# A change to a kernel

A Trainium2 kernel in raw Bass. Each change is traced through the code before it is run; then its result is given, and at the end why.

## The inputs

From the reference program:

~~~python
kernel_name = 'mk_recurrent_d2_jaxref_r8_15bdc5'
~~~

The reference program's inputs, by name, type and shape:

~~~text
L0_attn_x: float32 [2, 1024, 256]
L0_attn_time_maa_x: float32 [1, 1, 256]
L0_attn_time_maa_w: float32 [1, 1, 256]
L0_attn_time_maa_k: float32 [1, 1, 256]
L0_attn_time_maa_v: float32 [1, 1, 256]
L0_attn_time_maa_r: float32 [1, 1, 256]
L0_attn_time_maa_g: float32 [1, 1, 256]
L0_attn_time_maa_w1: float32 [256, 160]
L0_attn_time_maa_w2: float32 [5, 32, 256]
L0_attn_time_decay: float32 [1, 1, 256]
L0_attn_time_decay_w1: float32 [256, 64]
L0_attn_time_decay_w2: float32 [64, 256]
L0_attn_time_faaaa: float32 [4, 64]
L0_attn_W_r: float32 [256, 256]
L0_attn_W_k: float32 [256, 256]
L0_attn_W_v: float32 [256, 256]
L0_attn_W_g: float32 [256, 256]
L0_attn_W_o: float32 [256, 256]
L0_attn_ln_gamma: float32 [256]
L0_attn_ln_beta: float32 [256]
L0_ffn_w_gate: float32 [256, 1024]
L0_ffn_w_up: float32 [256, 1024]
L0_ffn_w_down: float32 [1024, 256]
L1_attn_w_in: float32 [1024, 256]
L1_attn_w_param: float32 [1032, 256]
L1_attn_w_out: float32 [256, 512]
L1_ffn_w_gate: float32 [1024, 256]
L1_ffn_w_up: float32 [1024, 256]
L1_ffn_w_down: float32 [256, 1024]
~~~

## The kernel

This version passes the check below. Parts that the changes do not touch are left out, as marked.

~~~python
from contextlib import ExitStack
import concourse.bass as bass
from concourse import mybir
F32 = mybir.dt.float32
BF16 = mybir.dt.bfloat16
I8 = mybir.dt.int8
ALU = mybir.AluOpType
ACT = mybir.ActivationFunctionType
AX = mybir.AxisListType
P = 128
TOKENS, BATCH, C = 2048, 2, 256
T = 256
NT = TOKENS // T
NQ = T // P
CH = C // P
HEADS, HD = 4, 64
DMIX, NMIX, DDEC = 32, 5, 64
HID = 1024
# ... lines 19 to 28 left out
VEC = {n: i for i, n in enumerate(["maa_x", "maa_w", "maa_k", "maa_v", "maa_r", "maa_g", "decay", "bonus", "gamma", "beta"])}
FEAT = {"w": 0, "k": 1, "v": 2, "r": 3, "g": 4}
FILLS = [["xT", "mix_w", "dw", "k", "L0", "k0T", "p3g", "F0"],
         ["p0g", "mix_k", "p1g", "mix_g", "L1", "kv", "p3u", "yT"],
         ["p0u", "mix_r", "p1u", "r", "g", "p2g", "Y0", "s0"],
         ["a", "mix_v", "w", "v", "p2u", "Y1"],
         ["xT1", "csum", "C1", "bt0", "sc1", "ys1", "n1u", "n3u"],
         ["dt", "B0", "res0", "bt1", "sc3", "n0g", "n2g", "s1"],
         ["X0", "B1", "res1", "sc0", "st", "n0u", "n2u", "F1"],
         ["X1", "C0", "csT", "sc2", "ys0", "n1g", "n3g"]]
BANKS = len(FILLS)
RING = BANKS // 2
BANK = {n: b for b, names in enumerate(FILLS) for n in names}
NTH = {n: i + 1 for names in FILLS for i, n in enumerate(names)}
PER = [len(names) for names in FILLS]
LAST_FILLS = ["xT1", "dt", "X0", "X1", "csum", "B0", "B1", "C0", "C1", "n0g", "n0u", "n1g", "n1u", "res0", "res1",
# ... lines 45 to 54 stand in the diff
class Tile:
    def __init__(self, reg, off=0, first=False, last=False):
        self.reg, self.off, self.first, self.last = reg, off, first, last
    def count(self, per, n):
        return n + per * self.off if self.reg is None else self.reg * per + (n + per * self.off)
    def place(self, name):
        if self.last:
            i = LAST_FILLS.index(name)
            return i % BANKS, FILLED_BEFORE[i % BANKS] + i // BANKS + 1
        if self.first:
            return FIRST[name]
        b = BANK[name]
        return b, self.count(PER[b], NTH[name] + EXTRA[b])
    def at(self):
        return self.off if self.reg is None else self.reg + self.off
    def next(self):
        return Tile(self.reg, self.off + 1)
def build_block(nc, A):
    with ExitStack() as ctx:
        def sb(name, shape, dt=F32):
            return ctx.enter_context(nc.sbuf_tensor(name, shape, dt))
        def sem(name):
            return ctx.enter_context(nc.semaphore(name))
        W = {n: sb("sb_" + n, list(A[n].shape)) for n in A
             if n not in ("x", "out", "cs_dram", "x_dram", "w_mix2b", "w_dec2")}
        low = sb("sb_mix2b_dec2", [P, C])
        W["w_mix2b"], W["w_dec2"] = low[0:DMIX, :], low[DDEC:P, :]
        vec = W["vecs"]
# ... lines 83 to 85 left out
        before = sb("before", [P, P])
        head_reset = sb("head_reset", [P, NQ * SH])
        keep = sb("keep", [P, NT + 1])
        half_neg = sb("half_neg", [P, 8])
# ... lines 90 to 112 left out
        head_var = sb("head_var", [P, NQ * HEADS])
# ... lines 114 to 131 left out
        to_end = sb("to_end", [P, NQ * SCH])
        chunk_dec = sb("chunk_dec", [P, SCH])
        sp = [sb(f"sp{i}", [P, NQ * SH]) for i in range(4)]
        S1 = sb("S1", [P, SCH, SD])
        gate = sb("gate", [P, SH // 2, T])
        thB = [sb(f"thB{i}", [P, 512]) for i in range(2)]
        thFB = sb("thFB", [P, NQ * C])
        hidB = sb("hidB", [P, 8, T])
        Xnat = gate[:, :, :].rearrange("p a b -> p (a b)").rearrange("p (q n) -> p q n", q=NQ)
        Brow, Xrow = (hidB[:, 4 * i:4 * i + 4, :].rearrange("p a b -> p (a b)").rearrange(
            "p (q c d) -> p q c d", q=NQ, c=SCH) for i in range(2))
        xn1 = habs[:, 0:2, :]
        psum = ctx.enter_context(nc.psum_tensor("psum", [P, BANKS, 512], F32))
        def ps(t, name):
            return psum[:, t.place(name)[0], :]
# ... lines 147 to 153 stand in the diff
        pool_step = sem("pool_step")
        act_step = sem("act_step")
        dve_step = sem("dve_step")
        passed = sem("passed")
        carry_ready = sem("carry_ready")
        xn_ready = sem("xn_ready")
        xn1_ready = sem("xn1_ready")
        xxx_ready = sem("xxx_ready")
        a_ready = sem("a_ready")
        mix_ready = sem("mix_ready")
        g_tanh = sem("g_tanh")
        lev_ready = sem("lev_ready")
        lev_done = sem("lev_done")
        lev_taken = sem("lev_taken")
        sums_ready = sem("sums_ready")
# ... lines 169 to 220 left out
        def wait_freed(eng, t, name):
            b, n = t.place(name)
            eng.wait_ge(freed[b], n + 1)
        def free(ins, t, name):
            ins.then_inc(freed[t.place(name)[0]], 1)
        def flat(t):
            return t[:, :, :].rearrange("p a b -> p (a b)")
        def block_decay(s):
            return dec[:, BLOCKS[s]:BLOCKS[s] + CH * T // s]
        cs_dram, x_dram = A["cs_dram"], A["x_dram"]
        def rounds(eng, one):
            one(Tile(None, 0, first=True), None)
            with eng.Fori(1, NT) as it:
                one(Tile(it), Tile(it, -1))
            one(None, Tile(None, NT - 1, last=True))
        @block.sync
        def _(sp_):
            def load(names, group):
# ... lines 239 to 244 stand in the diff
                sp_.wait_ge(s, value)
                sp_.sem_inc(passed, 1)
            def one(a, b, last=False):
                if a:
                    wait(xn_ready, a.count(1, 1))
                    sp_.dma_start(X[:, :, :], tokens("x", a.at() * T if last else a.next().at() * T)).then_inc(x_loaded, 16)
                    wait(x1_saved, a.count(1, 1))
                    if b:
                        wait(xn1_ready, b.count(1, 1))
                    sp_.dma_start(x1[:, :, :], tokens("x", a.at() * T)).then_inc(x1_loaded, 16)
                if b:
                    wait_freed(sp_, b, "X1")
                    sp_.sem_inc(passed, 1)
                    wait(X_rows, b.count(16, 16))
                    sp_.dma_start(x_dram.rearrange("(q p n) -> p q n", q=NQ, p=P), Xnat).then_inc(X_stored, 16)
                    wait_freed(sp_, b, "csum")
                    sp_.sem_inc(passed, 1)
                    wait(cs_loaded, b.count(64, 16))
                    sp_.dma_start(cs_dram.rearrange("(q p h) -> p q h", q=NQ, p=P), cs_nat[:, :, :]).then_inc(cs_stored, 16)
                    wait(cs_stored, b.count(16, 32))
                    sp_.dma_start(cs16[:, :], cs_dram.rearrange("(c p) -> c p", p=P)).then_inc(cs_loaded, 16)
                    sp_.dma_start(flat(cs_row), cs_dram.partition_broadcast(P)).then_inc(cs_loaded, 16)
                    n = SEQ_T * SH
                    for q in range(NQ):
                        sp_.dma_start(cs_half[64 * q:64 * q + 64, :],
                                      cs_dram[q * n:(q + 1) * n].partition_broadcast(64)).then_inc(cs_loaded, 16)
                    wait(X_stored, b.count(16, 32))
                    sp_.dma_start(Xrow.rearrange("p q c d -> p (q c) d"),
                                  x_dram.rearrange("(c p d) -> p c d", p=P, d=SD)).then_inc(X_rows, 16)
                    wait(out_ready, b.count(1, 2))
                    sp_.dma_start(tokens("out", b.at() * T), thFB[:, :].rearrange("p (q c) -> p q c", q=NQ)).then_inc(
                        out_stored, 16)
            for s in (X_rows, X_stored, cs_stored, cs_loaded, out_stored):
                sp_.sem_inc(s, 16)
            for s in (x1_saved, out_ready):
# ... lines 280 to 288 stand in the diff
            one(Tile(None, 0, first=True), None)
            with sp_.Fori(1, NT - 1) as it:
                one(Tile(it), Tile(it, -1))
            one(Tile(None, NT - 1), Tile(None, NT - 2), last=True)
            one(None, Tile(None, NT - 1, last=True))
            sp_.wait_ge(out_stored, 16 * (NT + 1))
        @block.gpsimd
        def _(pool):
            steps = Steps(pool, pool_step)
            def did(ins):
                steps.did(ins)
                steps.after()
            g = nc.gpsimd
            did(g.memset(ident[:, :], 0.0))
            did(g.affine_select(out=ident[:, :], in_=ident[:, :], compare_op=ALU.not_equal, fill=1.0, base=0,
                                pattern=[[-1, P]], channel_multiplier=1))
            did(g.memset(half_neg[:, :], -0.5))
            g.memset(rstd[:, :], 1.0).then_inc(const_ready, 1)
            def rsqrt(count, out=rstd, var=var_eps, n=NQ):
                pool.wait_ge(var_ready, count)
                g.tensor_tensor(out[:, :], var[:, :], half_neg[:, 0:n], ALU.pow).then_inc(rstd_ready, 1)
            pool.wait_ge(const_ready, 2)
# ... lines 311 to 336 left out
            def one(a, b):
                if b:
                    pool.wait_ge(cs_loaded, b.count(64, 80))
                    pool.sem_inc(passed, 1)
                    g.affine_select(out=cs_row[:, :, :], in_=cs_row[:, :, :], compare_op=ALU.is_ge, fill=NEG, base=0,
                                    pattern=[[0, NQ * SCH], [1, P]], channel_multiplier=-1).then_inc(cs_masked, 1)
                if a:
                    rsqrt(a.count(3, 2))
                if b:
                    pool.wait_ge(cs_half_exp, b.count(1, 1))
                    wait_freed(pool, b, "C1")
                    g.tensor_tensor(cs_half[:, :], cs_half[:, :], BC[:, 1, :, :].rearrange("p t h -> p (t h)"),
                                    ALU.mult).then_inc(Cdec_ready, 1)
                if a:
                    rsqrt(a.count(3, 3), head_rstd, head_var, NQ * HEADS)
                    rsqrt(a.count(3, 4))
                steps.restart()
            rounds(pool, one)
        @block.scalar
        def _(act):
            steps = Steps(act, act_step)
            a_ = nc.scalar
            def ffn_tanh(t, name, buf, ready, made=None):
# ... lines 360 to 362 left out
                a_.activation(buf[:, :], ps(t, name + "g")[:, :], ACT.Tanh, scale=0.5).then_inc(ready, 1)
            def ffn_abs(t, n):
                wait_freed(act, t, f"p{n}u")
                if n >= 2:
                    act.wait_ge(beats_ready, t.count(1, 1))
                i = 2 * (n % 2)
                a_.activation(habs[:, i:i + 2, :], hid[:, 2 * n:2 * n + 2, :], ACT.Abs).then_inc(abs_ready, 1)
            def copy(t, dst, name, parts):
                wait_filled(act, t, name)
                free(a_.activation(dst, ps(t, name)[:, :].rearrange("p (h t) -> p h t", h=parts), ACT.Identity), t, name)
            def bc(t, name, which, pair):
                wait_filled(act, t, name)
                src = ps(t, name)[:, :].rearrange("p (m s t) -> p m s t", m=2, s=NQ)
                for par in range(2):
                    for s in range(NQ):
                        cols = BC[64 * s:64 * s + 64, which, :, :].rearrange("p t (m e) -> p e m t", e=2)
                        ins = a_.activation(cols[:, par, 2 * pair:2 * pair + 2, :],
                                            src[64 * par:64 * par + 64, :, s, :], ACT.Identity)
                free(ins, t, name)
            def x_copy(t, q):
                act.wait_ge(X_stored, t.count(16, 16))
                wait_filled(act, t, f"X{q}")
                free(a_.activation(Xnat[:, q, :], ps(t, f"X{q}")[:, :], ACT.Identity), t, f"X{q}")
            def xnT_copy(t):
                wait_filled(act, t, "xT")
                free(a_.activation(xnT[:, :, 1:T + 1], ps(t, "xT")[:, :].rearrange("p (h t) -> p h t", h=CH),
                                   ACT.Identity), t, "xT")
            def one(a, b):
                def res_tanhs(n):
                    wait_filled(act, b, f"res{n}")
                    a_.activation(gate[:, 2 * n:2 * n + 2, :].rearrange("p a b -> p (a b)"), ps(b, f"res{n}")[:, :],
                                  ACT.Tanh, scale=0.5).then_inc(res_tanh, 1)
                def L_exps(s):
                    act.wait_ge(cs_masked, b.count(1, 1))
                    for n in range(s * SCH, (s + 1) * SCH):
                        ins = a_.activation(cs_row[:, n, :], cs_row[:, n, :], ACT.Exp, bias=cs_col[:, n:n + 1])
                    ins.then_inc(L_exp, 1)
                def rank_tanh():
                    wait_filled(act, a, "a")
                    a_.activation(aT[:, :], ps(a, "a")[:, 0:T], ACT.Tanh).then_inc(a_ready, 1)
                    free(a_.activation(aT4, ps(a, "a")[0:DMIX, T:2 * T], ACT.Tanh), a, "a")
                def x1_kept():
                    act.wait_ge(x1_ready, b.count(1, 1))
                    act.wait_ge(out_ready, b.count(1, 1))
                    a_.activation(flat(x1_prev), flat(x1), ACT.Identity).then_inc(x1_saved, 1)
                def softplus():
                    wait_filled(act, b, "dt")
                    steps.did(a_.activation(sp[0][:, :], ps(b, "dt")[:, 0:NQ * SH], ACT.Abs))
                    steps.after()
                    steps.did(a_.activation(sp[1][:, :], sp[0][:, :], ACT.Exp, scale=-1.0))
                    steps.after()
                    a_.activation(sp[2][:, :], sp[1][:, :], ACT.Ln, bias=1.0).then_inc(soft_ready, 1)
                def decay_tanh():
                    wait_filled(act, a, "dw")
                    free(a_.activation(decT, ps(a, "dw")[DDEC:P, 0:T], ACT.Tanh), a, "dw")
                def decay_exp():
                    wait_filled(act, a, "w")
                    for h in range(CH):
                        ins = a_.activation(dec[:, h * T:(h + 1) * T], ps(a, "w")[:, h * T:(h + 1) * T], ACT.Exp,
                                            bias=vec[:, 2 * VEC["decay"] + h:2 * VEC["decay"] + h + 1])
                    free(ins, a, "w")
                def block_decays():
                    act.wait_ge(sums_ready, a.count(1, 1))
                    a_.activation(dec[:, :], dec[:, :], ACT.Exp, scale=-1.0).then_inc(dec_ready, 1)
                def receptances():
                    wait_filled(act, a, "r")
                    a_.activation(flat(rT), ps(a, "r")[:, :], ACT.Identity)
                    for h in range(CH):
                        u0 = 2 * VEC["bonus"] + h
                        ins = a_.activation(rU[:, h, :], ps(a, "r")[:, h * T:(h + 1) * T], ACT.Identity,
                                            scale=vec[:, u0:u0 + 1])
                    free(ins, a, "r")
                def gate_tanh():
                    wait_filled(act, a, "g")
                    a_.activation(flat(gT), ps(a, "g")[:, :], ACT.Tanh, scale=0.5).then_inc(g_tanh, 1)
                def sums_exp():
                    act.wait_ge(cs_loaded, b.count(64, 80))
                    steps.did(a_.activation(chunk_dec[:, :], cs_half[:, :].rearrange("p (c w) -> p c w", w=P)[:, :, P - 1],
                                            ACT.Exp))
                    steps.after()
                    a_.activation(cs_half[:, :], cs_half[:, :], ACT.Exp).then_inc(cs_half_exp, 1)
                def others():
                    wait_filled(act, a, "L0")
                    wait_filled(act, a, "L1")
                    for e in range(2):
                        free(a_.activation(other[:, e, :, :].rearrange("p g x -> p (g x)"), lev_pair[0:64, e, 0:CH * NQ * 64],
                                           ACT.Identity), a, f"L{e}")
                def end_exp():
                    act.wait_ge(end_arg, b.count(1, 1))
                    a_.activation(to_end[:, :], to_end[:, :], ACT.Exp).then_inc(to_end_ready, 1)
                def squares():
                    act.wait_ge(yc_ready, a.count(1, 1))
                    a_.activation(flat(ysq), flat(yc), ACT.Square).then_inc(ysq_ready, 1)
                def ffn_tanh_0():
                    wait_filled(act, a, "F0")
                    a_.activation(thF[:, :], ps(a, "F0")[:, :], ACT.Tanh, scale=0.25).then_inc(thF_ready, 1)
                def out_scaled():
                    wait_filled(act, a, "yT")
                    for h in range(CH):
                        g0, b0 = 2 * VEC["gamma"] + h, 2 * VEC["beta"] + h
                        ins = a_.activation(ynT[:, h, :], ps(a, "yT")[:, h * T:(h + 1) * T], ACT.Identity,
                                            scale=vec[:, g0:g0 + 1], bias=vec[:, b0:b0 + 1])
                    free(ins, a, "yT")
# ... lines 466 to 468 left out
                def ffn_tanh_1():
                    act.wait_ge(out_stored, b.count(16, 16))
                    wait_filled(act, b, "F1")
                    a_.activation(thFB[:, :], ps(b, "F1")[:, :], ACT.Tanh, scale=0.25).then_inc(thFB_ready, 1)
                if a and b:
# ... lines 474 to 479 left out
                    ffn_abs(a, 0)
# ... lines 481 to 485 left out
                    ffn_abs(a, 1)
                    block_decays()
                    receptances()
# ... lines 489 to 493 left out
                    gate_tanh()
# ... lines 495 to 505 left out
                    copy(a, y[:, :, :], "Y0", NQ)
                    ffn_abs(a, 2)
                    ffn_abs(a, 3)
                    ffn_tanh(b, "n0", thB[0], thB_ready)
                    squares()
                    ffn_tanh(b, "n1", thB[1], thB_ready)
                    ffn_tanh_0()
                    out_scaled()
                    ffn_tanh(b, "n2", thB[0], thB_ready, "n0")
                    ffn_tanh(b, "n3", thB[1], thB_ready, "n1")
                    next_copied()
                    ffn_tanh_1()
                elif a:
                    rank_tanh()
                    ffn_tanh(a, "p0", th[0], th_ready)
                    decay_tanh()
                    ffn_tanh(a, "p1", th[1], th_ready)
                    ffn_abs(a, 0)
                    decay_exp()
                    copy(a, kT[:, :, :], "k", CH)
                    block_decays()
# ... lines 527 to 539 stand in the diff
                    out_scaled()
                    next_copied()
                else:
                    copy(b, xn1T[:, :, :], "xT1", CH)
                    x1_kept()
                    softplus()
                    x_copy(b, 0)
                    x_copy(b, 1)
                    bc(b, "B0", 0, 0)
                    bc(b, "B1", 0, 1)
                    bc(b, "C0", 1, 0)
                    bc(b, "C1", 1, 1)
                    ffn_tanh(b, "n0", thB[0], thB_ready)
                    ffn_tanh(b, "n1", thB[1], thB_ready)
                    act.wait_ge(X_stored, b.count(16, 32))
                    res_tanhs(0)
                    res_tanhs(1)
                    sums_exp()
                    end_exp()
                    L_exps(0)
                    L_exps(1)
                    ffn_tanh(b, "n2", thB[0], thB_ready, "n0")
# ... lines 562 to 569 stand in the diff
        def _(dve):
            steps = Steps(dve, dve_step)
            did, after = steps.did, steps.after
            d = nc.vector
            for t in (flat(xnT), own[:, :, :, :].rearrange("p a b c -> p (a b c)"), S[:, :, :, :].rearrange("p a b c -> p (a b c)")):
                did(d.memset(t, 0.0))
            for t in (head_reset[:, :], keep[:, :]):
                did(d.memset(t, 1.0))
            after()
            for t in (head_reset[:, :].rearrange("p (a b) -> p a b", b=SH)[:, :, 0:1],
                      keep[:, 0:NT].rearrange("p (a b) -> p a b", b=NT // BATCH)[:, :, 0:1]):
                did(d.memset(t, 0.0))
            after()
            dve.sem_inc(const_ready, 1)
            def norm_stats(src):
# ... lines 585 to 600 left out
            dve.wait_ge(const_ready, 2)
# ... lines 602 to 604 left out
            dve.wait_ge(loads["vecs"], 16)
# ... lines 606 to 616 left out
            def hidden_p(t, n):
                hidden(t, f"p{n}", n, th[n % 2], th_ready, hid)
            def hidden_n(t, n):
                hidden(t, f"n{n}", n, thB[n % 2], thB_ready, hid if t.last else hidB)
            def mix_scaled(t, f):
                wait_filled(dve, t, "mix_" + f)
                for h in range(CH):
                    ins = d.scalar_tensor_tensor(out=mixed[f][:, h, :], in0=ps(t, "mix_" + f)[:, h * T:(h + 1) * T],
                                                 scalar=vcol("maa_" + f, h), in1=dxT[:, h, :],
                                                 op0=ALU.add, op1=ALU.mult)
                    if h == 0:
                        did(ins)
                free(ins, t, "mix_" + f)
            def mix_add(t, f):
                wait_freed(dve, t, "mix_" + f)
                d.tensor_tensor(mixed[f][:, :, :], mixed[f][:, :, :], xnT[:, :, 1:T + 1],
                                ALU.add).then_inc(mix_ready, 1)
# ... lines 634 to 658 left out
            def level_step(t, n):
                dve.wait_ge(lev_done, t.count(6, n + 1))
                if n == 0:
                    dve.sem_inc(passed, 1)
                    taken = did(d.copy_predicated(own[:, :, :, :].rearrange("p e g x -> p e (g x)"),
                                                  same[:, :].rearrange("p (e x) -> p e x", e=2), lev_pair[:, :, 0:256]))
                for ins in level_update(t, LEVELS[n]):
                    did(ins)
                if n == 0:
                    after(taken)
                level_take(n, 256 if n == 0 else 0).then_inc(lev_ready, 1)
            def last_update(t):
                wait_filled(dve, t, "L0")
                wait_filled(dve, t, "L1")
# ... lines 673 to 675 left out
            def sparse_compare(t, m, i):
                if i == 0:
                    dve.wait_ge(abs_ready, t.count(4, 2 * m + 2))
                first, count = (0, 3, 5)[i], 3 - i
                did(d.tensor_tensor(beats[:, first:first + count, :], habs[:, i:i + 1, :].to_broadcast([P, count, T]),
# ... lines 681 to 686 left out
            def sparse_sums():
                did(d.tensor_tensor(wins[:, 0:2, :], b3[:, :, 0, :], b3[:, :, 1, :], ALU.add))
                did(d.tensor_tensor(wins[:, 2:4, :], beats[:, 1:3, :], beats[:, 3:5, :], ALU.add))
# ... lines 690 to 694 left out
            def sparse_count():
                sparse_sums()
# ... lines 697 to 706 left out
            def differences(t):
                wait_freed(dve, t, "xT")
# ... lines 709 to 716 left out
            def one(a, b):
# ... lines 718 to 724 left out
                def next_stats():
                    dve.wait_ge(x_loaded, a.count(16, 32))
                    norm_stats(X)
# ... lines 728 to 731 left out
                def gate_0():
                    dve.wait_ge(g_tanh, a.count(1, 1))
                    free(d.scalar_tensor_tensor(out=flat(gT), in0=flat(gT), scalar=1.0, in1=ps(a, "g")[:, :],
                                                op0=ALU.add, op1=ALU.mult), a, "g")
                def states_0():
                    wait_filled(dve, a, "kv")
                    kv = ps(a, "kv")[:, :].rearrange("p (q h c) -> p q h c", q=NQ, h=CH)
                    for q in range(NQ):
                        if q:
                            after()
                        for h in range(CH):
                            whole = BLOCKS[128] + h * NQ + q
                            for par in range(2):
                                r, cols = slice(64 * par, 64 * par + 64), slice(64 * par, 64 * par + 64)
                                ins = d.scalar_tensor_tensor(out=S[r, q + 1, h, cols], in0=S[r, q, h, cols],
                                                             scalar=dec[r, whole:whole + 1], in1=kv[r, q, h, cols],
# ... lines 748 to 750 left out
                    free(ins, a, "kv")
                y3, yc3, ysq3 = (flat(t).rearrange("p (n d) -> p n d", d=HD) for t in (y, yc, ysq))
                def centred():
                    wait_freed(dve, a, "Y0")
                    wait_filled(dve, a, "Y1")
                    free(d.tensor_tensor(flat(y), flat(y), ps(a, "Y1"), ALU.add), a, "Y1")
                    wait_freed(dve, a, "Y1")
# ... lines 758 to 763 left out
                def variances():
# ... lines 765 to 767 left out
                    d.tensor_scalar(head_var[:, :], gsum[:, :], 1.0 / HD, GN_EPS, ALU.mult, ALU.add).then_inc(var_ready, 1)
# ... lines 769 to 776 left out
                def out_gated():
                    wait_freed(dve, a, "yT")
                    d.tensor_tensor(flat(ygT), flat(ynT), flat(gT), ALU.mult).then_inc(yg_ready, 1)
                def residual_0():
                    wait_filled(dve, a, "s0")
                    wait_freed(dve, a, "F0")
                    free(d.tensor_tensor(thF[:, :], thF[:, :], ps(a, "s0")[:, :], ALU.mult), a, "s0")
                    wait_freed(dve, a, "s0")
# ... lines 785 to 858 left out
                if a and b:
                    state_kept()
                    hidden_p(a, 0)
                    mix_scaled(a, "w")
                    mix_add(a, "w")
                    mix_scaled(a, "k")
                    prefixes()
                    mix_scaled(a, "r")
                    mix_add(a, "k")
                    mix_scaled(a, "v")
                    mix_add(a, "r")
                    hidden_p(a, 1)
                    sums()
                    mix_add(a, "v")
                    decay_sums(a)
                    mix_scaled(a, "g")
                    mix_add(a, "g")
                    dve.wait_ge(dec_ready, a.count(1, 1))
                    level_step(a, 0)
                    next_stats()
                    level_step(a, 1)
                    sparse_compare(a, 0, 0)
                    level_step(a, 2)
                    sparse_compare(a, 0, 1)
                    sparse_compare(a, 0, 2)
                    level_step(a, 3)
                    sparse_sums()
                    level_step(a, 4)
                    sparse_rest()
                    level_step(a, 5)
                    gate_0()
# ... lines 890 to 894 left out
                    hidden_p(a, 2)
# ... lines 896 to 898 left out
                    hidden_p(a, 3)
# ... lines 900 to 903 left out
                    gated_1()
                    sparse_select(1)
                    centred()
                    hidden_n(b, 0)
                    variances()
                    hidden_n(b, 1)
                    out_normed()
                    next_normed()
                    ffn_gate_0()
                    out_gated()
                    hidden_n(b, 2)
                    residual_0()
                    hidden_n(b, 3)
                    normed_1()
                    differences(a.next())
# ... lines 919 to 937 stand in the diff
                    sparse_compare(a, 0, 0)
                    level_step(a, 1)
# ... lines 940 to 961 stand in the diff
                    ffn_gate_0()
                    out_gated()
                    residual_0()
                    differences(a.next())
                    normed_1()
                else:
                    prefixes()
                    sums()
                    hidden_n(b, 0)
                    hidden_n(b, 1)
                    res_gate(0)
                    res_gate(1)
                    end_args()
                    B_decayed()
                    decayed_scores(0)
# ... lines 977 to 983 left out
            differences(Tile(None, 0, first=True))
            rounds(dve, one)
        @block.tensor
        def _(pe):
# ... lines 988 to 1004 left out
            def packed(n, width):
                return lambda h, c, w: W[n][:, h * width + c:h * width + c + w]
            def halves_of(t):
                return lambda h: t[:, h, :]
            def hidden_pair(t, name, w, pair, x):
                weights_first(t, name, packed(w, HID), CH, [2 * pair * P, (2 * pair + 1) * P], x)
            def project_p(t, n, suffix):
                hidden_pair(t, f"p{n}{suffix}", {"g": "f_gate", "u": "f_up"}[suffix], n, lambda h: xnT[:, h, 1:T + 1])
            def ffn_p(t, n):
                project_p(t, n, "g")
                project_p(t, n, "u")
# ... lines 1016 to 1018 left out
            def ffn_down(t, name, w, units):
                project(t, name, [(q * C, P, [units[:, m, q * P:(q + 1) * P] for m in range(8)],
                                   [W[w][:, m * C:(m + 1) * C] for m in range(8)]) for q in range(NQ)])
# ... lines 1022 to 1031 left out
            def mix_four(t):
                for f in "wkrv":
                    open_bank(t, "mix_" + f)
                for h in range(CH):
                    for f in "wkrv":
                        r = slice(32 * FEAT[f], 32 * FEAT[f] + 32)
                        ins = t_.matmul(ps(t, "mix_" + f)[:, h * T:(h + 1) * T], W["w_mix2a"][r, h * P:(h + 1) * P],
# ... lines 1039 to 1041 left out
            def mix_g(t):
                project(t, "mix_g", [(h * T, P, [W["w_mix2b"][:, h * P:(h + 1) * P]], [aT4]) for h in range(CH)])
            def proj(t, f):
                i = "rkvgo".index(f)
                weights_first(t, f, lambda h, c, w: W["w_rkvgo"][:, i * 2 * C + h * C + c:i * 2 * C + h * C + c + w],
# ... lines 1047 to 1058 left out
            def level_first(t):
                open_bank(t, "L0")
                open_bank(t, "L1")
# ... lines 1062 to 1079 left out
            def y_products(t):
                open_bank(t, "Y0")
                open_bank(t, "Y1")
                for q in range(NQ):
                    for h in range(CH):
                        n = q * C + h * P
                        t_.matmul(ps(t, "Y1")[:, n:n + P], rT[:, h, q * P:(q + 1) * P], S[:, q, h, :],
                                  start=(n == 0), stop=False, skip_group_check=True)
                lo, hi = slice(0, 64), slice(64, P)
                for q in range(NQ):
                    for hd in range(HEADS):
                        e, g, c = hd % 2, (hd // 2) * NQ + q, slice(hd * HD, hd * HD + HD)
                        out = slice(q * C + hd * HD, q * C + hd * HD + HD)
                        t_.matmul(ps(t, "Y0")[lo, out], own[lo, e, g, :], v[lo, q, c], start=True, stop=True,
                                  skip_group_check=True)
                        last_1 = t_.matmul(ps(t, "Y1")[hi, out], own[hi, e, g, :], v[hi, q, c], start=False, stop=True,
                                           skip_group_check=True)
                        last_0 = t_.matmul(ps(t, "Y0")[hi, out], other[:, e, g, :], v[lo, q, c], start=True, stop=True,
                                           skip_group_check=True)
                close_bank(last_0, t, "Y0")
                close_bank(last_1, t, "Y1")
            def tokens_first(w, width, q, col):
                return (col, P, [xn1T[:, h, q * P:(q + 1) * P] for h in range(CH)],
                        [W[w][:, h * width:(h + 1) * width] for h in range(CH)])
# ... lines 1104 to 1137 left out
                            cd = cs_half[r, c * P:(c + 1) * P].rearrange("p (n e) -> p e n", e=2)
                            ins[s] = t_.matmul(y_out(t, s, c, par), S1[r, c, :], cd[:, par, :], start=False, stop=True,
                                               skip_group_check=True)
                for s in range(NQ):
                    close_bank(ins[s], t, f"ys{s}")
            def loaded(first, group, count):
                if first:
                    pe.wait_ge(loads[group], 16 * count)
            def one(a, b):
                first_a, first_b = not b, a and b and (a.reg is not None)
                def rank_mix():
                    pe.wait_ge(xxx_ready, a.count(1, 1))
                    loaded(first_a, "mix", 3)
                    w1 = packed("w_mix1", NMIX * DMIX)
                    project(a, "a", [(0, P, [w1(h, 0, P) for h in range(CH)], [xxxT[:, h, :] for h in range(CH)]),
# ... lines 1153 to 1159 stand in the diff
                    mix_four(a)
                def decay_in():
                    loaded(first_a, "proj", 3)
                    pe.wait_ge(mix_ready, a.count(5, 1))
                    project(a, "dw", [(0, DDEC, [W["w_dec1"][:, h * DDEC:(h + 1) * DDEC] for h in range(CH)],
                                       [mixed["w"][:, h, :] for h in range(CH)])], first_row=DDEC)
                def decay_out():
                    wait_freed(pe, a, "dw")
                    project(a, "w", [(h * T, P, [W["w_dec2"][:, h * P:(h + 1) * P]], [decT]) for h in range(CH)])
# ... lines 1169 to 1177 stand in the diff
                    pe.wait_ge(mix_ready, a.count(5, 4))
                    project(a, "v", [(q * C, P, [mixed["v"][:, h, q * P:(q + 1) * P] for h in range(CH)],
                                      [W["w_rkvgo"][:, 4 * C + h * C:4 * C + (h + 1) * C] for h in range(CH)])
                                     for q in range(NQ)])
                def gate_in():
                    pe.wait_ge(mix_ready, a.count(5, 5))
                    proj(a, "g")
                def first_levels():
                    wait_freed(pe, a, "k")
                    wait_freed(pe, a, "r")
                    level_first(a)
                def keys_turned():
                    pe.wait_ge(k0_ready, a.count(1, 1))
                    open_bank(a, "k0T")
                    for q in range(NQ):
# ... lines 1193 to 1196 left out
                def chunk_states():
# ... lines 1198 to 1200 left out
                    project(a, "kv", [(q * C + h * P, P, [k0n[:, q, h * P:(h + 1) * P]], [v[:, q, h * P:(h + 1) * P]])
                                      for q in range(NQ) for h in range(CH)])
                def outputs():
                    wait_freed(pe, a, "kv")
                    wait_freed(pe, a, "L0")
                    wait_freed(pe, a, "L1")
                    pe.wait_ge(q0_ready, a.count(1, 1))
                    y_products(a)
                def down_0():
                    loaded(first_a, "down0", 1)
                    pe.wait_ge(sparse_ready, a.count(2, 2))
                    ffn_down(a, "F0", "f_down", hid)
                def out_turned():
                    pe.wait_ge(yn_ready, a.count(1, 1))
                    transposes(a, "yT", y)
                def out_0():
                    pe.wait_ge(yg_ready, a.count(1, 1))
                    project(a, "s0", [(q * C, P, [ygT[:, h, q * P:(q + 1) * P] for h in range(CH)],
                                       [W["w_rkvgo"][:, 8 * C + h * C:8 * C + (h + 1) * C] for h in range(CH)])
                                      for q in range(NQ)])
                def next_turned():
                    pe.wait_ge(xn_ready, a.count(1, 2))
                    transposes(a.next(), "xT", xn)
# ... lines 1224 to 1226 left out
                def steps_and_X0():
                    loaded(first_b, "ssd", 6)
# ... lines 1229 to 1271 left out
                def across():
# ... lines 1273 to 1276 left out
                    loaded(first_b, "ffn1", 3)
                def out_1():
                    wait_freed(pe, b, "ys0")
                    wait_freed(pe, b, "ys1")
                    project(b, "s1", [(q * C, P, [gate[:, m, q * P:(q + 1) * P] for m in range(SH // 2)],
                                       [W["w_sout"][:, m * C:(m + 1) * C] for m in range(SH // 2)])
                                      for q in range(NQ)])
                if a and b:
                    gates_0()
                    turned_1()
                    rank_mix()
                    steps_and_X0()
                    mixes()
                    X1()
                    decay_in()
                    ffn_p(a, 1)
# ... lines 1293 to 1298 stand in the diff
                    ssd_proj(b, "B0", "w_B", 0)
                    ssd_proj(b, "B1", "w_B", 1)
                    level(a, 1)
                    ssd_proj(b, "C0", "w_C", 0)
                    level(a, 2)
                    ssd_proj(b, "C1", "w_C", 1)
                    level(a, 3)
                    gate_in()
                    level(a, 4)
                    ssd_proj(b, "res0", "w_res", 0)
                    level(a, 5)
                    ssd_proj(b, "res1", "w_res", 1)
                    level_last(a)
                    project_p(a, 2, "g")
                    keys_turned()
                    turned_sums()
                    turned_B()
                    project_p(a, 2, "u")
                    chunk_states()
                    project_p(a, 3, "g")
                    scores(0)
                    project_p(a, 3, "u")
                    scores(1)
                    states()
                    outputs()
                    within()
                    across()
                    ffn_n(b, 0)
                    ffn_n(b, 1)
                    down_0()
                    out_turned()
                    ffn_n(b, 2)
                    out_0()
                    ffn_n(b, 3)
                    next_turned()
# ... lines 1334 to 1350 stand in the diff
                    project_p(a, 2, "u")
                    level(a, 3)
                    project_p(a, 3, "g")
# ... lines 1354 to 1359 stand in the diff
                    outputs()
                    down_0()
                    out_turned()
                    out_0()
                    next_turned()
                else:
                    turned_1()
                    steps_and_X0()
                    X1()
                    carries()
                    for name, w in (("B", "w_B"), ("C", "w_C")):
                        for half in range(2):
                            ssd_proj(b, f"{name}{half}", w, half)
                    ffn_n(b, 0)
                    ffn_n(b, 1)
# ... lines 1375 to 1389 left out
            pe.wait_ge(const_ready, 2)
            pe.wait_ge(xn_ready, 1)
            transposes(Tile(None, 0, first=True), "xT", xn)
            rounds(pe, one)
# ... lines 1394 to 1397 left out
def _layout(np, v):
    pre = "L0_attn_"
    vecs = np.stack([v[pre + n].reshape(C) for n in
                     ("time_maa_x", "time_maa_w", "time_maa_k", "time_maa_v", "time_maa_r", "time_maa_g",
                      "time_decay", "time_faaaa", "ln_gamma", "ln_beta")])
    out = {"x": v[pre + "x"].reshape(TOKENS, C),
           "vecs": vecs.reshape(len(VEC), CH, P).transpose(2, 0, 1).reshape(P, len(VEC) * CH),
# ... lines 1405 to 1410 left out
    def units(w):
        return w.reshape(C, 2, P, 4).transpose(0, 1, 3, 2).reshape(C, HID)
    out["f_gate"] = _tiles(np, units(v["L0_ffn_w_gate"]))
    out["f_up"] = _tiles(np, units(v["L0_ffn_w_up"]))
# ... lines 1415 to 1442 left out
~~~

## The check

Each version is built for the chip and then run in the instruction-level simulator with its race detector on. The run must end, and the outputs must be finite and agree with the reference within bounds. A version can fail by a data race, a semaphore race, a deadlock, NaN or inf, wrong values, a read of memory that it has not written, or a refusal by the build. The simulator fills memory that was never written with NaN and refuses most reads of bytes that still belong to an earlier tile. The race detector takes semaphore waits and drains, with what follows from them, as order. Queue order serves between TensorE's matmuls and transposes, except in the row-tile case below; on another engine it does not order a compute instruction's write after an earlier compute instruction's read, whatever the distance. It also counts as data races, when nothing orders them, two engines on one PSUM bank and 32-partition quadrant, reads included; two matmuls from different row tiles of one tiling mode into one bank and quadrant; and two Pool instructions in which different Q7 cores both read or both write the same 16 partitions, the cores being counted from each operand's start partition. A wait on an engine's compute instruction covers its earlier compute instructions. Most reads of SBUF or PSUM bytes last written under another tensor's name are refused, padding included.

## Change 1, to the kernel above

~~~diff
--- before.py
+++ after.py
@@ -45,10 +45,10 @@
               "csT", "bt0", "bt1", "sc0", "sc2", "sc1", "sc3", "n2g", "n2u", "st", "n3g", "n3u", "ys0", "ys1", "F1",
               "s1"]
 FIRST_FILLS = [["xT", "mix_w", "dw", "k", "L0", "k0T", "F0"],
-               ["mix_k", "mix_g", "L1", "kv", "yT"],
+               ["mix_k", "L1", "kv", "yT"],
                ["mix_r", "r", "g", "Y0", "s0"],
                ["a", "mix_v", "w", "v", "Y1"],
-               ["p0g", "p2g"], ["p0u", "p2u"], ["p1g", "p3g"], ["p1u", "p3u"]]
+               ["p0g", "mix_g", "p2g"], ["p0u", "p2u"], ["p1g", "p3g"], ["p1u", "p3u"]]
 FIRST = {n: (b, i + 1) for b, names in enumerate(FIRST_FILLS) for i, n in enumerate(names)}
 EXTRA = [len(names) - (PER[b] if b < RING else 0) for b, names in enumerate(FIRST_FILLS)]
 FILLED_BEFORE = [EXTRA[b] + (NT * PER[b] + (b == BANK["xT"]) if b < RING else (NT - 1) * PER[b]) for b in range(BANKS)]
@@ -147,7 +147,7 @@
         lev_pair = psum[:, BANK["L0"]:BANK["L0"] + 2, :]
         filled = [sem(f"filled{b}") for b in range(BANKS)]
         freed = [sem(f"freed{b}") for b in range(BANKS)]
-        loads = {g: sem("loads_" + g) for g in ("vecs", "ffn0", "mix", "proj", "down0", "ssd", "ffn1")}
+        loads = {g: sem("loads_" + g) for g in ("vecs", "ffn0", "ffn0_rest", "mix", "proj", "down0", "ssd", "ffn1")}
         x_loaded = sem("x_loaded")
         const_ready = sem("const_ready")
         masks_ready = sem("masks_ready")
@@ -239,6 +239,10 @@
                 for n in names:
                     dst = W[n] if n in ("w_mix2b", "w_dec2") else W[n][:, :]
                     sp_.dma_start(dst, A[n]).then_inc(loads[group], 16)
+            def ffn_units(first, end, group):
+                for n in ("f_gate", "f_up"):
+                    sp_.dma_start(W[n].rearrange("p (h c) -> p h c", h=CH)[:, :, first:end],
+                                  A[n].rearrange("p (h c) -> p h c", h=CH)[:, :, first:end]).then_inc(loads[group], 16)
             def tokens(name, first):
                 return A[name][bass.ds(first, T), :].rearrange("(q p) c -> p q c", p=P)
             def wait(s, value):
@@ -280,9 +284,10 @@
                 sp_.sem_inc(s, 1)
             sp_.dma_start(X[:, :, :], tokens("x", 0)).then_inc(x_loaded, 16)
             load(["vecs"], "vecs")
+            ffn_units(0, 2 * P, "ffn0")
             load(["w_mix1", "w_mix2a", "w_mix2b"], "mix")
-            load(["f_gate", "f_up"], "ffn0")
             load(["w_dec1", "w_dec2", "w_rkvgo"], "proj")
+            ffn_units(2 * P, HID, "ffn0_rest")
             load(["f_down"], "down0")
             load(["w_dt", "w_X", "w_B", "w_C", "w_res", "w_sout"], "ssd")
             load(["n_gate", "n_up", "n_down"], "ffn1")
@@ -527,13 +532,13 @@
                     receptances()
                     copy(a, v[:, :, :], "v", NQ)
                     ffn_abs(a, 1)
-                    gate_tanh()
                     ffn_tanh(a, "p2", th[0], th_ready, "p0")
                     ffn_tanh(a, "p3", th[1], th_ready, "p1")
                     ffn_abs(a, 2)
+                    ffn_abs(a, 3)
                     others()
-                    ffn_abs(a, 3)
                     copy(a, k0n[:, :, :], "k0T", NQ)
+                    gate_tanh()
                     copy(a, y[:, :, :], "Y0", NQ)
                     squares()
                     ffn_tanh_0()
@@ -562,8 +567,9 @@
                     ffn_tanh(b, "n3", thB[1], thB_ready, "n1")
                     ffn_tanh_1()
                 steps.restart()
+            act.wait_ge(const_ready, 2)
+            a_.activation(head_var[:, :], half_neg[:, :], ACT.Identity)
             act.wait_ge(loads["vecs"], 16)
-            act.wait_ge(const_ready, 2)
             xnT_copy(Tile(None, 0, first=True))
             rounds(act, one)
         @block.vector
@@ -919,19 +925,18 @@
                     result()
                 elif a:
                     state_kept()
-                    hidden_p(a, 0)
                     mix_scaled(a, "w")
                     mix_add(a, "w")
                     mix_scaled(a, "k")
                     mix_add(a, "k")
+                    hidden_p(a, 0)
                     mix_scaled(a, "r")
                     mix_add(a, "r")
                     mix_scaled(a, "v")
                     mix_add(a, "v")
                     decay_sums(a)
                     hidden_p(a, 1)
-                    mix_scaled(a, "g")
-                    mix_add(a, "g")
+                    next_stats()
                     dve.wait_ge(masks_ready, 1)
                     dve.wait_ge(dec_ready, a.count(1, 1))
                     level_step(a, 0)
@@ -940,22 +945,23 @@
                     sparse_compare(a, 0, 1)
                     sparse_compare(a, 0, 2)
                     level_step(a, 2)
-                    gate_0()
-                    sparse_sums()
+                    mix_scaled(a, "g")
+                    mix_add(a, "g")
                     level_step(a, 3)
                     hidden_p(a, 2)
                     level_step(a, 4)
+                    sparse_sums()
+                    hidden_p(a, 3)
+                    level_step(a, 5)
                     sparse_rest()
-                    level_step(a, 5)
-                    hidden_p(a, 3)
                     last_update(a)
                     sparse_select(0)
                     compare(1)
                     states_0()
                     sparse_count()
                     sparse_select(1)
-                    next_stats()
                     centred()
+                    gate_0()
                     variances()
                     out_normed()
                     next_normed()
@@ -1153,7 +1159,6 @@
                                      (T, DMIX, [w1(h, P, DMIX) for h in range(CH)], [xxxT[:, h, :] for h in range(CH)])])
                 def gates_0():
                     wait_freed(pe, a, "xT")
-                    loaded(first_a, "ffn0", 2)
                     ffn_p(a, 0)
                 def mixes():
                     pe.wait_ge(a_ready, a.count(1, 1))
@@ -1169,9 +1174,10 @@
                 def keys():
                     pe.wait_ge(mix_ready, a.count(5, 2))
                     proj(a, "k")
-                def receptances():
+                def gate_mix():
                     wait_freed(pe, a, "a")
                     mix_g(a)
+                def receptances():
                     pe.wait_ge(mix_ready, a.count(5, 3))
                     proj(a, "r")
                 def values():
@@ -1293,6 +1299,7 @@
                     carries()
                     decay_out()
                     keys()
+                    gate_mix()
                     receptances()
                     values()
                     first_levels()
@@ -1334,17 +1341,22 @@
                     out_1()
                     ffn_1(b, hidB)
                 elif a:
+                    wait_freed(pe, a, "xT")
+                    pe.wait_ge(loads["ffn0"], 32)
+                    project_p(a, 0, "g")
                     rank_mix()
-                    gates_0()
+                    project_p(a, 0, "u")
                     mixes()
-                    ffn_p(a, 1)
                     decay_in()
+                    pe.wait_ge(loads["ffn0_rest"], 32)
+                    project_p(a, 1, "g")
                     decay_out()
+                    project_p(a, 1, "u")
                     keys()
                     receptances()
                     values()
                     first_levels()
-                    gate_in()
+                    gate_mix()
                     level(a, 1)
                     project_p(a, 2, "g")
                     level(a, 2)
@@ -1354,6 +1366,7 @@
                     level(a, 4)
                     project_p(a, 3, "u")
                     level(a, 5)
+                    gate_in()
                     level_last(a)
                     keys_turned()
                     chunk_states()
~~~

### Trace

1. The diff, hunk by hunk.
 - FIRST_FILLS: `mix_g` moves from bank 1 to bank 4, between `p0g` and `p2g`. EXTRA, FILLED_BEFORE and FIRST follow.
 - New semaphore group `ffn0_rest`.
 - `ffn_units` loads column ranges of `f_gate` and `f_up`. `ffn0` takes 0..256 and `ffn0_rest` takes 256..1024.
 - The sync queue's load order changes.
 - ACT, first trip: `gate_tanh` moves after the `k0T` copy, and `ffn_abs(a, 3)` moves before `others`.
 - ACT prologue: an Identity activation reads `half_neg` into `head_var`, after `const_ready` 2.
 - DVE, first trip: `hidden_p(a, 0)` moves after the `k` mix and `next_stats` moves early. `mix_scaled/mix_add "g"` move after `level_step(a, 2)`, `gate_0` moves after `centred`, and the sparse work is shuffled.
 - PE: the `ffn0` wait leaves `gates_0`. `gate_mix` is split out of `receptances`.
 - PE steady trip: `gate_mix()` is added before `receptances()`.
 - PE first trip: the p0 and p1 projections are interleaved, `gate_mix` follows `first_levels`, and `gate_in` follows `level(a, 5)`.

2. Fill counts. PER = [8,8,8,6,8,8,8,7] and RING = 4. The new first lengths are 7,4,5,5,3,2,2,2, so EXTRA = [-1,-4,-3,-1,3,2,2,2]. Tile 1 `p0g` sits in bank 1 at 1 - 4 + 8 = 5, just after 4 first fills. Tile 0 `xT1` sits in bank 4 at 1 + 3 = 4, just after 3. For tile 1 `xT`, bank 0 gives 1 - 1 + 8 = 8, just after 7. A middle trip at it = 3 puts `p0g` at 21 = 4 + 2*8 + 1. FILLED_BEFORE[4] = 3 + 7*8 = 59, so the last tile's first bank-4 fill is 60. The numbering is consistent.

3. Loads. With CH = 2 and HID = 1024, `ffn_units(0, 256)` covers the units of pair 0 in both halves, two DMAs per group, so the full count is 32. `pe.wait_ge(loads["ffn0"], 32)` precedes `project_p(a, 0, "g")`, and `pe.wait_ge(loads["ffn0_rest"], 32)` precedes `project_p(a, 1, "g")`. `hidden_pair` names columns 2*pair*P and (2*pair+1)*P, so pair 0 ends at 256 and pairs 1 to 3 lie in the rest. Every weight byte is waited for before its first use, and PE's later tiles follow these waits in program order.

4. New ACT activation. `half_neg` is [P, 8] and `head_var` is [P, NQ*HEADS] = [P, 8], so the shapes agree. The Pool memset of `half_neg` is followed through `did` by a step wait before `const_ready` rises, and ACT waits for 2. DVE's later write of `head_var` in `variances` comes after waits on later ACT instructions (such as the Y0 copy's free), which cover earlier ACT work. That write-after-write is ordered.

5. Could `mix_g` in bank 4 block PE? PE issues, on the first trip: `first_levels()`, `gate_mix()`, `level(a, 1)`, `project_p(a, 2, "g")`, `level(a, 2)`. The places are p0g = (4,1), mix_g = (4,2), p2g = (4,3). The body of `open_bank` is left out, but a refill of a bank has to wait for its previous fill to be freed, and `freed[b]` is counted to n + 1 for fill n. So p2g needs mix_g freed, that is `freed[4]` = 3.

6. Who frees mix_g? Only DVE's `free(ins, t, "mix_" + f)` in `mix_scaled(a, "g")`. In the new DVE order that follows `level_step(a, 2)`, which begins with `dve.wait_ge(lev_done, t.count(6, n + 1))`, value 3 for tile 0. The increments themselves are in left-out lines. The multiplier of 6 per tile and the waits for 1 to 6 match `level_first` plus `level` 1 to 5, with `level_last` signalled by the fills of L0 and L1 that `last_update` waits for. The third increment therefore belongs to `level(a, 2)`.

7. By hand: PE finishes `first_levels` (lev_done 1), then `mix_g`, then `level(a, 1)` once DVE's step 0 has raised `lev_ready` (lev_done 2). PE then stops at p2g, waiting for mix_g to be freed. DVE finishes step 1 and the compares and stops at step 2, waiting for lev_done 3. PE's `level(a, 2)` stands behind p2g in the same program order. Neither can move. In the old order, mix_g was freed before level_step 0, so this cycle is new.

8. Does the moved `gate_0` add another? FIRST_FILLS bank 2 is `mix_r, r, g, Y0, s0`. Filling Y0 needs g freed, and g is freed only by `gate_0`'s `free(..., a, "g")`; `gate_tanh` increments `g_tanh` only. DVE now runs `centred()` first, and its first line is `wait_freed(dve, a, "Y0")`. Y0 is freed by ACT's `copy(a, y, "Y0", NQ)` after PE's `y_products`, whose `open_bank(t, "Y0")` needs g freed. So DVE waits for Y0 while Y0 waits for a later DVE instruction. This is a second, independent cycle, resting only on bank order and the printed free.

9. Remaining moves. `gate_in` after `level(a, 5)` waits for `mix_ready` 5 from `mix_add(a, "g")`, which would come before `level_step(a, 3)`, so alone it is harmless. Early `next_stats` waits for `x_loaded` 32. Sync issues that load after `xn_ready` 1, given in the prologue, so no loop forms there. On ACT, `ffn_abs(a, 3)` before `others` needs p3u freed by `hidden_p(a, 3)`, which precedes `last_update`, so it adds no cycle. The steady `gate_mix(); receptances()` keeps the old instruction sequence.

10. Could a race or a bad read come earlier? If PE did not wait to reopen a bank, p2g would overwrite mix_g before DVE reads it. But p2g already had to follow p0g in that bank and Y0 already had to follow g, with no other printed wait holding either, so `open_bank` must carry it. The data accesses before the stop are held by the waits checked above.

11. Weighing: two cycles in the first trip, both on every schedule, the p2g/mix_g/level 2 one met first and the Y0/g one behind it. The forecast is a deadlock on tile 0, with no output written.

Verdict before the run: it deadlocks (chance of passing: 2 in 100).

### Result

The version deadlocked.

~~~text
DeadlockException: Deadlock detected!
simulate(): machine quiescent with 33 timeline(s) still parked — deadlock:
  core 0 I-1534: parked on SemWait { wait: SyncWait { sync_type: semaphore, id: 112, ant_name: Some("freed4"), wait_mode: sem_ge_imm, wait_value: Some(3), wait_reg: None }, receive_overhead_ns: 29 }
  core 0 I-307: parked on SemWait { wait: SyncWait { sync_type: semaphore, id: 152, ant_name: Some("var_ready"), wait_mode: sem_ge_imm, wait_value: Some(3), wait_reg: None }, receive_overhead_ns: 35 }
  core 0 I-392: parked on SemWait { wait: SyncWait { sync_type: semaphore, id: 104, ant_name: Some("filled4"), wait_mode: sem_ge_imm, wait_value: Some(3), wait_reg: None }, receive_overhead_ns: 4 }
  core 0 I-814: parked on SemWait { wait: SyncWait { sync_type: semaphore, id: 139, ant_name: Some("lev_done"), wait_mode: sem_ge_imm, wait_value: Some(3), wait_reg: None }, receive_overhead_ns: 7 }
[cut]
~~~

## Trying a fix

Steps 7 and 8 found this. The message's `freed4` 3 is PE at p2g, and `lev_done` 3 is DVE at step 2; the Y0/g cycle stands behind them. DVE must free mix_g before `level_step(a, 2)` and g before `centred()`; moving these keeps PE's new order.

~~~diff
--- before.py
+++ after.py
@@ -945,7 +945,7 @@
                     sparse_compare(a, 0, 1)
                     sparse_compare(a, 0, 2)
-                    level_step(a, 2)
                     mix_scaled(a, "g")
                     mix_add(a, "g")
+                    level_step(a, 2)
                     level_step(a, 3)
                     hidden_p(a, 2)
@@ -961,6 +961,6 @@
                     sparse_count()
                     sparse_select(1)
+                    gate_0()
                     centred()
-                    gate_0()
                     variances()
                     out_normed()
~~~

PE issues `gate_mix()` before `level(a, 1)`, so DVE can free mix_g before it needs level 2. `gate_0` follows `states_0`, whose kv fill likely needs ACT's k0T copy; `gate_tanh` comes next, so g is freed before Y0 is opened. No fill count changes. The remaining risk is a same-engine hazard among the moved sparse operations, whose waits are partly left out; the deadlock hid anything after level 2. Chance of passing: 77 in 100.

The patched version passed the check.

The run confirms that the patched order ends with values in bounds; it was not run on a chip. The patch cures both cycles and gives up only the two latest DVE placements. "DVE must free mix_g before `level_step(a, 2)`" is too strong: issuing `project_p(a, 2, "g")` after `level(a, 2)` would also break that cycle. Neither hunk was tested alone, and the failing run never reached the Y0/g cycle.

## Why change 1 failed

The rule is read from the code: fill n of a bank waits for the release of the fill before it, and each engine's waits run in program order. The body of `open_bank` is left out, but the parked values fit. Before the change `mix_g` was released ahead of `level_step(a, 0)` and `g` ahead of `centred()`. A chip would hang too, since these are the kernel's own semaphore waits; not run there.

The trace in hindsight. The trace's forecast of a deadlock was right. Steps 5 to 7 decided it, and they rested on the left-out bodies of `open_bank` and `level`; the parked waits bear that reading out.

Step 10 is false in "with no other printed wait holding either": before the change `outputs()` had `wait_freed(pe, a, "kv")`, released by `states_0` after `gate_0`, so a printed wait already held Y0 behind g. The other half is false too: `decay_in()` waits for the first `mix_ready`, which DVE raised after `hidden_p(a, 0)`, so p2g was already held behind the use of p0g, as far as the left-out body of `hidden` can be read from its arguments. Its inference about `open_bank` was weaker than stated, though its conclusion stands.

Step 8 is too strong in "resting only on bank order and the printed free": its cycle also rests on the left-out body of `open_bank`.

To carry over. When a fill moves to another bank, its release moves later in an engine's order, or the next fill of its bank moves earlier, take that next fill and check that the release does not wait, through any chain, on that next fill itself or on work the filling engine issues after it.
